# A change to a kernel

A Trainium2 kernel in raw Bass. Each change is traced through the code before it is run; then its result is given, and at the end why.

## The inputs

From the reference program:

~~~python
kernel_name = 'mk_xattn_ffn_d2_seqx_r8_52d185'
~~~

The reference program's inputs, by name, type and shape:

~~~text
x: float32 [4, 256, 256]
ctx_512: float32 [4, 256, 64]
mask_SxS2_bk1: bool [256, 256]
mask_BxS2_bf0: bool [4, 256]
L0_xattn_Wq: float32 [2048, 256]
L0_xattn_w_kc_q: float32 [16, 128, 192]
L0_xattn_w_kc_kv: float32 [16, 128, 64]
L0_xattn_W_qr: float32 [16, 192, 64]
L0_xattn_W_kr: float32 [16, 64, 64]
L0_xattn_Wo: float32 [256, 2048]
L0_ffn_w_fc: float32 [1024, 256]
L0_ffn_w_proj: float32 [256, 1024]
L1_xattn_Wq: float32 [64, 64]
L1_xattn_bq: float32 [64]
L1_xattn_Wk: float32 [64, 64]
L1_xattn_bk: float32 [64]
L1_ffn_w_router: float32 [256]
L1_ffn_b_router: float32 []
L1_ffn_norm1_w: float32 [256]
L1_ffn_wv: float32 [256, 256]
L1_ffn_bv: float32 [256]
L1_ffn_wo: float32 [256, 256]
L1_ffn_norm2_w: float32 [256]
L1_ffn_w_gate: float32 [256, 704]
L1_ffn_w_up: float32 [256, 704]
L1_ffn_w_down: float32 [704, 256]
~~~

## The kernel

This version passes the check below. Parts that the changes do not touch are left out, as marked.

~~~python
from contextlib import ExitStack
import concourse.bass as bass
from concourse import mybir
ALU = mybir.AluOpType
ACT = mybir.ActivationFunctionType
AX = mybir.AxisListType.X
F32 = mybir.dt.float32
F32R = mybir.dt.float32r
BF16 = mybir.dt.bfloat16
U16 = mybir.dt.uint16
U8 = mybir.dt.uint8
ABSMAX = bass.bass_isa.ReduceOp.absmax
P = 128
B, S, D = 4, 256, 256
TOK = B * S
NT = TOK // P
DK = D // P
H, K, DC, DCQ, R = 16, 128, 64, 192, 64
PAIRS = H // 2
RT = 2 * DCQ // P
CH = 512
FF0 = 4 * D
FT0 = FF0 // P
FF1 = 704
FT1 = -(-FF1 // P)
HK1 = 64
FP8_MAX = 448.0
# ... lines 28 to 41 stand in the diff
W8_PIECES = 2 * DK * FF0 // PIECE
C_WQ = 0
C_KCQ = C_WQ + 2 * D
C_KCKV = C_KCQ + 2 * DCQ
C_WO = C_KCKV + 2 * DC
# ... lines 47 to 50 left out
A_ID = 0
A_CT = A_ID + P
A_ST = A_CT + S
# ... lines 54 to 61 left out
def build(nc, x, ctx_t, ctx_n, blob, const_a, const_b, wq1_t, wk1_t, attn_mask, key_mask,
          w_fc_t, w_proj_t, small, w_router, wv_t, wo, w_gate, w_up, w_down, out):
    with ExitStack() as ctx:
        def sb(name, shape, dt=F32):
            return ctx.enter_context(nc.sbuf_tensor(name, shape, dt))
        def sem(name):
            return ctx.enter_context(nc.semaphore(name))
        xs = sb("xs", [P, NT, D])
        xn = sb("xn", [P, NT, D])
# ... lines 71 to 77 stand in the diff
        wkvo = sb("wkvo", [P, PAIRS, D])
        prob = [sb(f"prob_{i}", [P, 2, S]) for i in range(PROBS)]
        probT = [sb(f"probT_{i}", [P, 2, S]) for i in range(2)]
        negmax = sb("negmax", [P, 2, 2])
        rsum = sb("rsum", [P, PROBS, 2])
        rinv = sb("rinv", [P, PROBS, 2])
        ctxn = prob[PROBS - 1][:].rearrange("p a s -> p (a s)").rearrange("p (t d) -> p t d", t=NT)
        cT = sb("cT", [P, PAIRS, TOK])
# ... lines 86 to 90 left out
        stats = sb("stats", [P, NT, 6])
# ... lines 92 to 104 left out
        pad = ca[:, A_CT:A_CT + P]
        ones = ca[:, A_ST:A_ST + P]
        wcol = sb("wcol", [P, 1])
        wdiag = sb("wdiag", [P, 2])
        ws = sb("ws", [P, 2])
        wsi = sb("wsi", [P, 2])
        wsi20 = sb("wsi20", [P, 2])
        spread = sb("spread", [P, 3, NT])
# ... lines 113 to 117 left out
        with ExitStack() as loop_only:
            def part(name, shape, dt=F32R):
                return loop_only.enter_context(nc.sbuf_tensor(name, shape, dt))
# ... lines 121 to 146 left out
        wst = xn[:].rearrange("p t d -> p (t d)")
        wst2 = ctxT[:].rearrange("p a t -> p (a t)")
# ... lines 149 to 160 left out
        bank = [ctx.enter_context(nc.psum_tensor(f"bank{i}", [P, 512], F32)) for i in range(8)]
        pq, pu, pT, pW = bank[0], bank[2], bank[4], bank[7]
        pS, pV = [bank[1], bank[3]], [bank[5], bank[6]]
# ... lines 164 to 169 left out
        d_wqk1, d_fc, d_pr, d_ffn1, d_wvo, d_out = (sem(n) for n in
# ... lines 171 to 178 left out
        kv_turned, kv_ready, kv_parts, kva_ready = (sem(n) for n in
                                                    ("kv_turned", "kv_ready", "kv_parts", "kva_ready"))
        prep_ready, w1_high, w1_parts = sem("prep_ready"), sem("w1_high"), sem("w1_parts")
        wqk_high, wqk_parts = sem("wqk_high"), sem("wqk_parts")
        wkvo_ready = sem("wkvo_ready")
        turned_high, kv_high = sem("turned_high"), sem("kv_high")
        rot_ready, joined, rope_high = sem("rot_ready"), sem("joined"), sem("rope_high")
        rope_low = sem("rope_low")
        u_high, ctx1_here, q_ready = sem("u_high"), sem("ctx1_here"), sem("q_ready")
        u_ready, u_copied = sem("u_ready"), sem("u_copied")
        scores_ready, max_ready, probs_ready = sem("scores_ready"), sem("max_ready"), sem("probs_ready")
        probsT_ready, probsT_copied = sem("probsT_ready"), sem("probsT_copied")
        sum_turned, normed, pv_ready, cT_copied = sem("sum_turned"), sem("normed"), sem("pv_ready"), sem("cT_copied")
        attn_ready, x1_ready = sem("attn_ready"), sem("x1_ready")
        wmax_ready, wmax_turned, wdiag_ready = sem("wmax_ready"), sem("wmax_turned"), sem("wdiag_ready")
        wmax_here, wscale_ready, wcast_ready, w8_ready = (sem(n) for n in
# ... lines 195 to 214 left out
        ident = ca[:, A_ID:A_ID + P]
# ... lines 216 to 223 left out
        def w8_piece(j):
            half, lo = j // (W8_PIECES // 2), j % (W8_PIECES // 2) * PIECE
            dst = (wfc8, wpr8)[half][:].rearrange("p a b -> p (a b)")
            return half, (wst, wst2)[half][:, lo:lo + PIECE], dst[:, lo:lo + PIECE], \
                bf_m[:].rearrange("p a t -> p (a t)")[:, j % 4 * PIECE:(j % 4 + 1) * PIECE]
# ... lines 229 to 249 left out
        def _(sp):
# ... lines 251 to 261 left out
            sp.dma_start(wst.rearrange("p (k f) -> p k f", k=DK),
                         w_fc_t.rearrange("(k p) f -> p k f", p=P)).then_inc(d_fc, 16)
            sp.wait_ge(kv_ready, 1)
            sp.dma_start(wst2.rearrange("p (k f) -> p k f", k=FT0),
                         w_proj_t.rearrange("(k p) f -> p k f", p=P)).then_inc(d_pr, 16)
# ... lines 267 to 269 left out
            sp.wait_ge(prep_ready, PREPS * PAIRS)
            sp.dma_start(wg, w_gate.rearrange("(k p) f -> p k f", p=P)).then_inc(d_ffn1, 16)
            sp.dma_start(wu, w_up.rearrange("(k p) f -> p k f", p=P)).then_inc(d_ffn1, 16)
            sp.wait_ge(scores_ready, NUNIT * PAIRS)
# ... lines 274 to 292 left out
        def _(pool):
            steps = [0]
            def in_order(ins):
                steps[0] += 1
                ins.then_inc(pool_step, 1)
                pool.wait_ge(pool_step, steps[0])
            def power(n, a, b, o):
                pool.wait_ge(variance_ready, n)
# ... lines 301 to 307 stand in the diff
            def turn_keys(i, tab):
                t = ca[:, tab:tab + S].unsqueeze(1).to_broadcast([P, B, S])
                cv = ctxT[:, i, :].rearrange("p (b s) -> p b s", b=B)
                pool.tensor_tensor(cv, cv, t, ALU.mult).then_inc(kv_turned, 1)
            def join(n, z):
                pool.wait_ge(rot_ready, RT * n + 2 + z)
                low, up, rz = rots(n)
                if z:
                    pool.tensor_tensor(rz[:, 0, :], rz[:, 0, :], rz[:, 1, :], ALU.add).then_inc(joined, 1)
                else:
                    pool.tensor_tensor(low, low, up, ALU.add).then_inc(joined, 1)
            def norm_probs(n):
                pool.wait_ge(sum_turned, n + 1)
                p = prob[n % PROBS]
                pool.tensor_tensor(p[:], p[:], rinv[:, n % PROBS, :].unsqueeze(2).to_broadcast([P, 2, S]),
                                   ALU.mult).then_inc(normed, 1)
            turn_keys(0, A_CT)
            join(0, 0)
            join(0, 1)
            turn_keys(1, A_ST)
# ... lines 328 to 334 stand in the diff
            hd = DC // 2
            for a in range(2):
                pool.tensor_tensor(ka[:, :, a, :], cx[:, :, a, :], cosn[:, a, :].unsqueeze(1).to_broadcast([P, B, DC]),
                                   ALU.mult)
                for lo, other in ((0, hd), (hd, 0)):
                    ins = pool.tensor_tensor(kt[:, :, a, lo:lo + hd], cx[:, :, a, other:other + hd],
                                             sinn[:, a, lo:lo + hd].unsqueeze(1).to_broadcast([P, B, hd]), ALU.mult)
            in_order(ins)
            in_order(pool.tensor_tensor(kv_rows, kv_rows, kt.rearrange("p b a d -> p (b a) d"), ALU.add))
# ... lines 344 to 356 stand in the diff
            for b in range(B):
                mb = mbias[:, 2 * b:2 * b + 2, :]
                kb = ktmp[:, b * S:(b + 1) * S].unsqueeze(1).to_broadcast([P, 2, S])
                in_order(pool.tensor_scalar(mb, mA[:], MASKED, None, ALU.mult))
                ins = pool.tensor_tensor(mb, mb, kb, ALU.add)
            ins.then_inc(mbias_ready, 1)
            pool.wait_ge(d_small, 16)
            pool.wait_ge(rot_ready, ALLQ)
# ... lines 365 to 376 left out
            for t in range(NT):
                pool.tensor_scalar(xn[:, t, :], xs[:, t, :], negmean[:, t:t + 1], xscale[:, t:t + 1],
                                   ALU.add, ALU.mult).then_inc(v_ready, 1)
# ... lines 380 to 386 left out
            pool.tensor_tensor(qk1[:], xs[:], xn[:], ALU.add).then_inc(base_ready, 1)
        @block.scalar
        def _(act):
            def turned_copy(first, dst, done, parts):
                for n, i in enumerate(parts):
                    act.wait_ge(turned, first + n + 1)
                    act.copy(dst[:, i % 2, (i // 2) * CH:(i // 2 + 1) * CH], bank[4 + i][:]).then_inc(done, 1)
            def fold_copy(f, i):
                pW = fold_bank(f, i)
                act.wait_ge(prep_ready, PREPS * f + i + 1)
                if i < 2:
                    for to, src in w1_parts_of(w1[f % 2][0], i, pW):
                        ins = act.copy(to, src)
                    ins.then_inc(w1_high, 1)
                elif i == 2:
                    act.copy(wqk[f % 2][0][:], pW[:, 0:RT * P]).then_inc(wqk_high, 1)
                else:
                    act.copy(wkvo[:, f, :], pW[:, 0:D]).then_inc(wkvo_ready, 1)
# ... lines 405 to 409 left out
            def rope_high_xy(n):
                act.wait_ge(joined, 2 * n + 1)
                if n >= 2:
                    act.wait_ge(u_ready, RT * (n - 2) + 2)
                act.copy(qr[n % 2][0][:, 0:2, :], rots(n)[0]).then_inc(rope_high, 1)
            def rope_high_z(n):
                act.wait_ge(joined, 2 * n + 2)
                if n >= 2:
                    act.wait_ge(u_ready, RT * (n - 2) + 3)
                act.copy(qr[n % 2][0][:, 2, :], rots(n)[2][:, 0, :]).then_inc(rope_high, 1)
            def u_copy(n):
                act.wait_ge(u_ready, RT * (n + 1))
                if n >= 2:
                    act.wait_ge(scores_ready, NUNIT // 2 * (n - 1))
                for h in range(2):
                    lo, hi = h * DC, (h + 1) * DC
                    ins = act.copy(uT[n % 2][lo:hi, h, :], pu[lo:hi, :])
                ins.then_inc(u_high, 1)
            fold_copy(0, 3)
            fold_copy(1, 0)
            rope_high_xy(0)
            rope_high_z(0)
            fold_copy(1, 1)
            act.wait_ge(kv_ready, 1)
            act.copy(kvT[0][:], ktmp[:]).then_inc(kv_high, 1)
            rope_high_xy(1)
# ... lines 436 to 479 stand in the diff
                    act.activation(steps_x[:, t, :], xn[:, t, :], ACT.Abs, scale=2.0 ** 20).then_inc(m_ready, 1)
            def x8T_copies(c):
                act.wait_ge(x8T_ready, c + 1)
                for k in range(DK):
                    act.copy(x8T[:, k, c * CH:(c + 1) * CH],
                             bank[4 + 2 * c + k][:].bitcast(BF16)[:, 0:CH]).then_inc(x8T_copied, 1)
# ... lines 486 to 491 left out
            for i in range(2):
                for c in range(2):
                    n = 2 * i + c
                    act.wait_ge(qk_ready, n + 1)
                    act.activation(proj1[:, i, c * CH:(c + 1) * CH], bank[4 + n][0:HK1, :], ACT.Identity,
                                   bias=sm[0:HK1, M_BQ + i:M_BQ + i + 1]).then_inc(qk_copied, 1)
# ... lines 498 to 501 left out
            for n in range(2 * FT0):
                z_square(n)
                if n in QK_AFTER:
                    b = QK_AFTER.index(n)
                    act.wait_ge(qk_ready, 4 + b + 1)
                    act.activation(qk1[:, 2 * b:2 * b + 2, :].rearrange("p a s -> p (a s)"), bank[4 + b][:], ACT.Copy,
                                   scale=float(HK1) ** -0.5).then_inc(qk_copied, 1)
            act.wait_ge(hscale_ready, 1)
            act.wait_ge(w8_ready, W8_PIECES)
            act.wait_ge(mbias_ready, 1)
            act.wait_ge(z2_ready, 2 * FT0)
            for t in range(NT):
# ... lines 514 to 519 left out
                act.activation(v, r, ACT.Copy, scale=sc[:, 0:1]).then_inc(square_ready, 1)
            for k in range(DK):
                act.wait_ge(vo_ready, k + 1)
                act.activation(wvo[:, k, :], bank[k][:, 0:D], ACT.Copy,
                               scale=sm[:, M_N1 + k:M_N1 + k + 1]).then_inc(vo_copied, 1)
            act.wait_ge(vo_ready, 3)
            act.copy(bvo, bank[2][:, 0:D]).then_inc(vo_copied, 1)
            def softmax(c):
                act.wait_ge(gated_ready, c + 1)
                for t in range(4 * c, 4 * c + 4):
                    act.activation(xn[:, t, :], xn[:, t, :], ACT.Exp, bias=c_m[:, t:t + 1],
                                   accum_out=ssq[:, t:t + 1]).then_inc(soft_ready, 1)
# ... lines 532 to 553 left out
        def _(dve):
            steps = [0]
            def in_order(ins):
                steps[0] += 1
                ins.then_inc(dve_step, 1)
                dve.wait_ge(dve_step, steps[0])
# ... lines 560 to 578 left out
            def w1_low(f, i):
                dve.wait_ge(w1_high, 2 * f + i + 1)
                for (to, src), (high, _) in zip(w1_parts_of(w1[f % 2][1], i, fold_bank(f, i)),
                                                w1_parts_of(w1[f % 2][0], i, fold_bank(f, i))):
                    ins = dve.tensor_tensor(to, src, high.bitcast(F32), ALU.subtract)
                ins.then_inc(w1_parts, 1)
            def wqk_low(f):
                dve.wait_ge(wqk_high, f + 1)
                dve.tensor_tensor(wqk[f % 2][1][:], fold_bank(f, 2)[:, 0:RT * P], wqk[f % 2][0][:].bitcast(F32),
                                  ALU.subtract).then_inc(wqk_parts, 1)
            def turned_low(i):
                dst = (i % 2, slice((i // 2) * CH, (i // 2 + 1) * CH))
# ... lines 591 to 597 left out
            def rope(m):
                n, r = m // RT, m % RT
                low, up, rz = rots(n)
                dve.wait_ge(q_ready, m + 1)
                src = q_bank(m)
                if r == 0:
                    if n >= 2:
                        dve.wait_ge(rope_low, 2 * n - 1)
                    dve.tensor_tensor(tokens(low[:, 0, :]), tokens(src[:]), angles(cosq, 0), ALU.mult)
                    ins = dve.tensor_tensor(tokens(low[:, 1, :]), tokens(src[:]), angles(sinq, 0), ALU.mult)
                elif r == 1:
                    dve.tensor_tensor(tokens(up[:, 0, :]), tokens(src[:]), angles(sinq, 1), ALU.mult)
                    ins = dve.tensor_tensor(tokens(up[:, 1, :]), tokens(src[:]), angles(cosq, 1), ALU.mult)
                else:
                    if n >= 2:
                        dve.wait_ge(rope_low, 2 * n)
                    dve.tensor_tensor(tokens(rz[:, 0, :]), tokens(src[:]), angles(cosq, 2), ALU.mult)
                    for lo, to in ((0, DC), (DC, 0)):
                        ins = dve.tensor_tensor(tokens(rz[to:to + DC, 1, :]), tokens(src[lo:lo + DC, :]),
                                                angles(sinq, 2, lo, lo + DC), ALU.mult)
                ins.then_inc(rot_ready, 1)
            def rope_lows(n, half):
                dve.wait_ge(rope_high, 2 * n + half + 1)
                r = slice(0, 2) if half == 0 else slice(2, 3)
                src = rots(n)[0] if half == 0 else rots(n)[2][:, 0:1, :]
                dve.tensor_tensor(qr[n % 2][1][:, r, :], src, qr[n % 2][0][:, r, :].bitcast(F32),
                                  ALU.subtract).then_inc(rope_low, 1)
# ... lines 625 to 633 left out
            dve.tensor_copy(ident16[:], ident).then_inc(ident16_ready, 1)
# ... lines 635 to 642 left out
            def u_low(n):
                dve.wait_ge(u_high, n + 1)
                for h in range(2):
                    lo, hi, other = h * DC, (h + 1) * DC, (1 - h) * DC
                    ins = dve.tensor_tensor(uT[n % 2][other:other + DC, h, :], pu[lo:hi, :],
                                            uT[n % 2][lo:hi, h, :].bitcast(F32), ALU.subtract)
                ins.then_inc(u_copied, 1)
# ... lines 650 to 655 left out
            rope(4)
            rope_lows(0, 1)
            dve.wait_ge(kv_turned, 2)
            dve.tensor_tensor(ktmp[:], ctxT[:, 0, :], ctxT[:, 1, :], ALU.add).then_inc(kv_ready, 1)
            w1_low(1, 1)
            dve.wait_ge(kv_high, 1)
            dve.tensor_tensor(kvT[1][:], ktmp[:], kvT[0][:].bitcast(F32), ALU.subtract).then_inc(kv_parts, 1)
            u_low(0)
# ... lines 664 to 734 stand in the diff
            dve.tensor_scalar(negmean[:], mean, -1.0, None, ALU.mult)
            dve.tensor_tensor(spread[:, 0, :], spread[:, 0, :], mean, ALU.subtract)
            in_order(dve.tensor_tensor(spread[:, 1, :], mean, spread[:, 1, :], ALU.subtract))
            in_order(dve.tensor_tensor(spread[:, 2, :], spread[:, 0, :], spread[:, 1, :], ALU.max))
            newton(2, rstd)
            in_order(dve.tensor_tensor(spread[:, 0, :], spread[:, 2, :], rstd[:], ALU.mult))
            dve.tensor_reduce(pad[:, 0:1], spread[:, 0, :], AX, ALU.max).then_inc(pad_ready, 1)
# ... lines 742 to 744 left out
            dve.tensor_scalar(cast[:, 0:1], sc[:, 4:5], FP8_MAX * 1e-6, row0, ALU.max, ALU.mult).then_inc(cast_ready, 1)
# ... lines 746 to 748 left out
            dve.wait_ge(w8_ready, W8_PIECES)
            dve.tensor_scalar(xscale[:], rstd[:], sc[:, 3:4], None, ALU.mult).then_inc(inv_ready, 1)
            for t in range(NT):
# ... lines 752 to 754 left out
                dve.scalar_tensor_tensor(out=x8[:, t, :], in0=steps_x[:, t, :], scalar=1.5 * 2.0 ** 14, in1=xn[:, t, :],
                                         op0=ALU.max, op1=ALU.subtract).then_inc(x8_ready, 1)
            for n in range(2 * FT0):
                c, ft = n // FT0, n % FT0
                dve.wait_ge(z_ready, n + 1)
                dve.tensor_scalar(relu[:, ft, c * CH:(c + 1) * CH], bank[n % 4][:], 0.0, 0.0, ALU.max, ALU.max,
                                  accum_out=zmax[:, n:n + 1]).then_inc(z_copied, 1)
            dve.wait_ge(z_copied, 2 * FT0)
            dve.wait_ge(everywhere, 1)
            dve.tensor_reduce(pad[:, 0:1], zmax[:], AX, ALU.max).then_inc(pad_ready, 1)
# ... lines 765 to 775 left out
            dve.tensor_scalar(cast[:, 2:3], sc[:, 6:7], ws[:, 1:2], row0, ALU.mult, ALU.mult).then_inc(cast_ready, 1)
            dve.wait_ge(everywhere, 2)
            dve.tensor_copy(sc[:, 0:3], bank[3][:, 0:3]).then_inc(hscale_ready, 1)
# ... lines 779 to 785 left out
            half = NT // 2
# ... lines 787 to 875 left out
            for n in range(2 * FT1):
# ... lines 877 to 886 left out
                if n == 4:
                    dve.wait_ge(d_router, 16)
                    for t in range(NT):
                        ins = dve.scalar_tensor_tensor(out=wst2[:, t * D:(t + 1) * D], in0=xn[:, t, :], scalar=1.0,
                                                       in1=wr[:], op0=ALU.mult, op1=ALU.mult,
                                                       accum_out=score[:, t:t + 1])
# ... lines 893 to 895 left out
                if 0 <= t:
                    dve.wait_ge(base_ready, 1)
                    dve.tensor_tensor(atbuf(t), atbuf(t), qk1[:, t, :], ALU.add).then_inc(base_added, 1)
# ... lines 899 to 905 left out
        def _(pe):
# ... lines 907 to 916 left out
                pe.matmul(o, a[0], b[1], start=False, stop=False)
                return pe.matmul(o, a[1], b[0], start=False, stop=stop)
            def prep(f, i):
                if i == 0:
                    pe.wait_ge(d_blob[f % NBLOB], 16 * (f // NBLOB + 1))
# ... lines 922 to 933 stand in the diff
                    o = pW[:, 0:2 * DCQ].rearrange("p (u h n) -> p u h n", u=2, h=2)
                    for h in range(2):
                        ins = pe.matmul(o[:, :, h, :], w_view(f, C_WQ, D)[:, h, i * P:(i + 1) * P],
                                        w_view(f, C_KCQ, DCQ)[:, h, :].rearrange("p (u n) -> p u n", u=2),
                                        start=True, stop=True)
                elif i == 2:
# ... lines 940 to 948 left out
            def latent_q(m):
                f, c, r = m // QSTEPS, m % QSTEPS // RT, m % RT
                if m % QSTEPS == 0:
                    pe.wait_ge(w1_parts, 2 * f + 2)
                if m in (0, RT):
                    pe.wait_ge(turned_copied, 2 * c + 2)
                if m > QSTEPS:
                    pe.wait_ge(rot_ready, m)
                elif m == QSTEPS:
                    pe.wait_ge(rot_ready, 1)
                for k in range(DK):
                    ins = product(q_bank(m)[:], [w[:, k, r * P:(r + 1) * P] for w in w1[f % 2]],
                                  [w[:, k, c * CH:(c + 1) * CH] for w in xnT], k == 0, k == DK - 1)
                ins.then_inc(q_ready, 1)
            def latent_u(n, r):
                f = n // 2
                pe.wait_ge(rope_low, 2 * n + r // 2 + 1)
                if r == 0:
                    pe.wait_ge(wqk_parts, f + 1)
                    if n:
# ... lines 969 to 977 stand in the diff
                else:
                    pe.wait_ge(rot_ready, 2 + n)
                for st in range(2):
                    at = (b % 2) * S + st * P
                    for i in range(2):
# ... lines 983 to 990 stand in the diff
                else:
                    pe.wait_ge(rot_ready, QSTEPS)
                for lt in range(2):
                    for st in range(2):
# ... lines 995 to 1013 stand in the diff
            turn(0, lambda t: xn[:, t, :], norm_ready, 0, (0, 1))
            prep(0, 2)
            turn(0, lambda t: xn[:, t, :], norm_ready, 0, (2, 3))
            for m in range(RT):
                latent_q(m)
            prep(0, 3)
            prep(1, 0)
            for m in range(RT, QSTEPS):
                latent_q(m)
            prep(1, 1)
            for r in range(RT):
# ... lines 1025 to 1083 stand in the diff
                pe.wait_ge(cast_ready, n)
                pe.matmul(bank[n + 1][:, 0:w], ones, cast[:, 0:w], start=True, stop=True).then_inc(everywhere, 1)
            def turn_x8(c):
                for t in range(4 * c, 4 * c + 4):
                    pe.wait_ge(x8_ready, t + 1)
                    for k in range(DK):
                        ins = pe.transpose(bank[4 + 2 * c + k][:].bitcast(BF16)[:, t % 4 * P:(t % 4 + 1) * P],
# ... lines 1091 to 1113 left out
            pe.wait_ge(w8_ready, W8_PIECES)
# ... lines 1115 to 1235 left out
    cut = P - HALF
# ... lines 1237 to 1264 left out
~~~

## The check

Each version is built for the chip and then run in the instruction-level simulator with its race detector on. The run must end, and the outputs must be finite and agree with the reference within bounds. A version can fail by a data race, a semaphore race, a deadlock, NaN or inf, wrong values, a read of memory that it has not written, or a refusal by the build. The simulator fills memory that was never written with NaN and refuses most reads of bytes that still belong to an earlier tile. The race detector takes semaphore waits and drains, with what follows from them, as order. Queue order serves between TensorE's matmuls and transposes, except in the row-tile case below; on another engine it does not order a compute instruction's write after an earlier compute instruction's read, whatever the distance. It also counts as data races, when nothing orders them, two engines on one PSUM bank and 32-partition quadrant, reads included; two matmuls from different row tiles of one tiling mode into one bank and quadrant; and two Pool instructions in which different Q7 cores both read or both write the same 16 partitions, the cores being counted from each operand's start partition. A wait on an engine's compute instruction covers its earlier compute instructions. Most reads of SBUF or PSUM bytes last written under another tensor's name are refused, padding included.

## Change 1, to the kernel above

~~~diff
--- before.py
+++ after.py
@@ -28,14 +28,30 @@
 MASKED = -1.5e38
 NUNIT = 2 * B
 SLOTS = 12
-OUT_BANK = (0, 7, 2, 1, 3, 4, 5, 6)
-EARLY = 3
+OUT_BANK = (0, 7, 2, 1)
+AHEAD = 4
 PREPS = 4
 PROBS = 3
 QK_AFTER = (4, 6, 11, 13)
 QSTEPS = 2 * RT
 ALLQ = PAIRS * QSTEPS
 GROUPS = 2 * PAIRS
+STEP = SLOTS // 2
+UNIT_AT = {0: 0, 1: 1, 3: 2, 4: 3}
+TURN_AFTER = 3
+CONTEXT_AT = 17
+LAST = STEP * (GROUPS - 1) + CONTEXT_AT + 3
+LAST_PAIR = SLOTS * PAIRS
+PREP_AT = (1, 5, 7, 11)
+def unit_at(s):
+    n, k = s // STEP - 2, UNIT_AT.get(s % STEP)
+    return 4 * n + k if k is not None and 0 <= n < GROUPS else None
+def batch_at(s):
+    n, late = divmod(s - CONTEXT_AT, STEP // 2)
+    return n if late == 0 and 0 <= n < B * PAIRS else None
+def last_pair_at(s):
+    n, late = divmod(s - LAST_PAIR - 7, STEP // 2)
+    return n if late == 0 and 0 <= n < B else None
 HALF = DCQ // 2
 Q_BANK = (0, 1, 3, 4, 5, 6)
 PIECE = 512
@@ -71,7 +87,7 @@
         ca = sb("ca", [P, CA])
         cb = sb("cb", [P, CB])
         ctxT = sb("ctxT", [P, 2, TOK])
-        kva = sb("kva", [P, (2 * NT + 1) * DC])
+        kva = sb("kva", [P, NT, DC])
         ktmp = sb("ktmp", [P, TOK])
         blobs = sb("blobs", [P, NBLOB * BLOB])
         wb = [blobs[:, i * BLOB:(i + 1) * BLOB] for i in range(NBLOB)]
@@ -301,7 +317,6 @@
                 pool.tensor_tensor(o, a, b, ALU.pow).then_inc(power_ready, 1)
             in_order(pool.memset(minus_half[:], -0.5))
             pool.memset(cast[:], 0.0)
-            in_order(pool.memset(kva[:], 0.0))
             power(1, c_ve[:], minus_half[:], c_y[:])
             pool.wait_ge(d_ca, 16)
             pool.wait_ge(d_ctx, 32)
@@ -328,7 +343,7 @@
             join(1, 0)
             kt = bf_m[:].rearrange("p a t -> p (a t)").bitcast(F32)[:, 0:NT * DC].rearrange("p (b a d) -> p b a d", b=B, a=2)
             cx = ctxn.rearrange("p (b a) d -> p b a d", b=B)
-            kv_rows = kva[:, DC:].rearrange("p (t d) -> p t d", t=NT)[:, :, 0:DC]
+            kv_rows = kva[:]
             ka = kv_rows.rearrange("p (b a) d -> p b a d", b=B)
             cosn = ca[:, A_CN:A_CN + 2 * DC].rearrange("p (a d) -> p a d", a=2)
             sinn = ca[:, A_SN:A_SN + 2 * DC].rearrange("p (a d) -> p a d", a=2)
@@ -344,13 +359,12 @@
             pool.memset(ones, 1.0)
             pool.memset(pad, 0.0).then_inc(kva_ready, 1)
             join(1, 1)
-            for it in range(1, PAIRS + 1):
-                for slot in range(SLOTS):
-                    m = QSTEPS * it + slot // 2
-                    if 2 <= slot <= NUNIT + 1:
-                        norm_probs(NUNIT * (it - 1) + slot - 2)
-                    if slot % 2 == 1 and m < ALLQ and m % RT:
-                        join(m // RT, m % RT - 1)
+            for s in range(SLOTS, LAST + 1):
+                m = s // 2
+                if unit_at(s - 1) is not None:
+                    norm_probs(unit_at(s - 1))
+                if s % 2 == 1 and m < ALLQ and m % RT:
+                    join(m // RT, m % RT - 1)
             pool.wait_ge(d_mask, 32)
             in_order(pool.tensor_scalar(ktmp[:].rearrange("p (b s) -> p b s", b=B), mK[:], MASKED, None,
                                         ALU.mult))
@@ -436,44 +450,44 @@
             u_copy(0)
             fold_copy(1, 2)
             fold_copy(1, 3)
-            for it in range(1, PAIRS + 1):
-                f, g = it, it - 1
-                for slot in range(SLOTS):
-                    m = QSTEPS * it + slot // 2
-                    if 4 <= slot <= NUNIT + 3:
-                        n = NUNIT * g + slot - 4
-                        act.wait_ge(probsT_ready, n + 1)
-                        if n >= 2:
-                            act.wait_ge(pv_ready, n - 1)
-                        act.copy(probT[n % 2][:].rearrange("p a s -> p (a s)"), pT[:]).then_inc(probsT_copied, 1)
-                    if 1 <= slot <= NUNIT:
-                        n = NUNIT * g + slot - 1
-                        act.wait_ge(max_ready, n + 1)
-                        if n >= PROBS:
-                            act.wait_ge(probsT_ready, n - PROBS + 1)
-                        elif n == PROBS - 1:
-                            act.wait_ge(kva_ready, 1)
-                        for st in range(2):
-                            ins = act.activation(prob[n % PROBS][:, st, :], pS[n % 2][:, st * S:(st + 1) * S], ACT.Exp,
-                                                 bias=negmax[:, n % 2, st:st + 1],
-                                                 accum_out=rsum[:, n % PROBS, st:st + 1])
-                        ins.then_inc(probs_ready, 1)
-                    if slot % 2 == 0 and m < ALLQ and m % RT == 2:
-                        rope_high_xy(m // RT)
-                    if slot % 2 == 0 and m < ALLQ + RT and m % RT == 0:
-                        rope_high_z(m // RT - 1)
-                    if slot % 2 == 1 and m % RT == 1 and m // RT - 1 < GROUPS:
-                        u_copy(m // RT - 1)
-                    if f + 1 < PAIRS and slot in (2, 4, 6, 8):
-                        fold_copy(f + 1, slot // 2 - 1)
-                    if 3 <= it < 3 + W8_PIECES // 2 and slot in (0, 11):
-                        j = 2 * (it - 3) + slot // 11
-                        half, src, _, step = w8_piece(j)
-                        act.wait_ge(wscale_ready, 1)
-                        if j >= 4:
-                            act.wait_ge(w8_ready, j - 3)
-                        act.activation(step, src, ACT.Abs, scale=wsi20[:, half:half + 1])
-                        act.activation(src, src, ACT.Copy, scale=wsi[:, half:half + 1]).then_inc(wcast_ready, 1)
+            for s in range(SLOTS, LAST + 1):
+                m, f, slot = s // 2, s // SLOTS, s % SLOTS
+                n = unit_at(s - TURN_AFTER - 1)
+                if n is not None:
+                    act.wait_ge(probsT_ready, n + 1)
+                    if n >= 2:
+                        act.wait_ge(pv_ready, n // 2)
+                    act.copy(probT[n % 2][:].rearrange("p a s -> p (a s)"), pT[:]).then_inc(probsT_copied, 1)
+                n = unit_at(s)
+                if n is not None:
+                    act.wait_ge(max_ready, n + 1)
+                    if n >= PROBS:
+                        act.wait_ge(probsT_ready, n - PROBS + 1)
+                    elif n == PROBS - 1:
+                        act.wait_ge(kva_ready, 1)
+                    for st in range(2):
+                        ins = act.activation(prob[n % PROBS][:, st, :], pS[n % 2][:, st * S:(st + 1) * S], ACT.Exp,
+                                             bias=negmax[:, n % 2, st:st + 1],
+                                             accum_out=rsum[:, n % PROBS, st:st + 1])
+                    ins.then_inc(probs_ready, 1)
+                if s % 2 == 0 and m < ALLQ and m % RT == 2:
+                    rope_high_xy(m // RT)
+                if s % 2 == 0 and m < ALLQ + RT and m % RT == 0:
+                    rope_high_z(m // RT - 1)
+                if s % 2 == 1 and m % RT == 1 and m // RT - 1 < GROUPS:
+                    u_copy(m // RT - 1)
+                if slot - 1 in PREP_AT and f + 1 < PAIRS:
+                    fold_copy(f + 1, PREP_AT.index(slot - 1))
+                if slot == 0 and 2 <= f < PAIRS:
+                    fold_copy(f, 3)
+                if 3 <= f < 3 + W8_PIECES // 2 and slot in (5, 11):
+                    j = 2 * (f - 3) + slot // 11
+                    half, src, _, step = w8_piece(j)
+                    act.wait_ge(wscale_ready, 1)
+                    if j >= 4:
+                        act.wait_ge(w8_ready, j - 3)
+                    act.activation(step, src, ACT.Abs, scale=wsi20[:, half:half + 1])
+                    act.activation(src, src, ACT.Copy, scale=wsi[:, half:half + 1]).then_inc(wcast_ready, 1)
             def step_sizes(c):
                 for t in range(4 * c, 4 * c + 4):
                     act.wait_ge(v_ready, t + 1)
@@ -664,71 +678,78 @@
             rope_lows(1, 0)
             rope(5)
             wqk_low(1)
-            for it in range(1, PAIRS + 1):
-                f, g = it, it - 1
-                for slot in range(SLOTS):
-                    m = QSTEPS * it + slot // 2
-                    if 1 <= slot <= NUNIT:
-                        n = NUNIT * g + slot - 1
-                        dve.wait_ge(scores_ready, n + 1)
-                        if n >= 2:
-                            dve.wait_ge(probs_ready, n - 1)
-                        dve.tensor_reduce(negmax[:, n % 2, :], pS[n % 2][:].rearrange("p (a s) -> p a s", a=2), AX, ALU.max,
-                                          negate=True).then_inc(max_ready, 1)
-                    if 2 <= slot <= NUNIT + 1:
-                        n = NUNIT * g + slot - 2
-                        dve.wait_ge(probs_ready, n + 1)
-                        dve.reciprocal(rinv[:, n % PROBS, :], rsum[:, n % PROBS, :]).then_inc(sum_turned, 1)
-                    if slot % 2 == 0 and m % RT == 2 and m // RT - 1 < GROUPS:
-                        u_low(m // RT - 1)
-                    if slot % 2 == 0 and m < ALLQ:
-                        rope(m)
-                    if slot % 2 == 1 and m < ALLQ and m % RT == 2:
-                        rope_lows(m // RT, 0)
-                    if slot % 2 == 1 and m < ALLQ + RT and m % RT == 0:
-                        rope_lows(m // RT - 1, 1)
-                    if slot >= 5 and slot % 2 == 1 and (slot - 5) // 2 < B:
-                        b = (slot - 5) // 2
-                        dve.wait_ge(pv_ready, NUNIT * g + 2 * b + 2)
-                        dve.tensor_copy(cT[:, g, b * S:(b + 1) * S], pV[b % 2][:, 0:S]).then_inc(cT_copied, 1)
-                    if f + 1 < PAIRS and slot in (2, 4):
-                        w1_low(f + 1, slot // 2 - 1)
-                    if f + 1 < PAIRS and slot == 6:
-                        wqk_low(f + 1)
-                    if it == 1 and slot == 10:
-                        dve.wait_ge(d_fc, 16)
-                        dve.wait_ge(kva_ready, 1)
-                        dve.tensor_reduce(pad[:, 0:1], wst, AX, ALU.max, apply_absolute_value=True)\
-                            .then_inc(wmax_ready, 1)
-                    if it == 1 and slot == 11:
-                        dve.wait_ge(d_pr, 16)
-                        dve.tensor_reduce(pad[:, 1:2], wst2, AX, ALU.max, apply_absolute_value=True)\
-                            .then_inc(wmax_ready, 1)
-                    if it == 2 and slot == 10:
-                        dve.wait_ge(wmax_turned, 1)
-                        in_order(dve.tensor_reduce(wcol[:], pW[:, 0:P], AX, ALU.max))
-                        dve.tensor_scalar(wdiag[:], ident[:, 0:2], wcol[:], None, ALU.mult).then_inc(wdiag_ready, 1)
-                    if it == 3 and slot == 0:
-                        dve.wait_ge(wmax_here, 1)
-                        in_order(dve.tensor_scalar(ws[:], pW[:, P:P + 2], 1.0 / FP8_MAX, 1e-6, ALU.mult, ALU.max))
-                        in_order(dve.reciprocal(wsi[:], ws[:]))
-                        dve.tensor_scalar(wsi20[:], wsi[:], 2.0 ** 20, None, ALU.mult).then_inc(wscale_ready, 1)
-                    if 3 <= it < 4 + W8_PIECES // 2 and slot in (1, 3):
-                        j = 2 * (it - 3) - (slot == 1)
-                        if 0 <= j < W8_PIECES:
-                            _, src, dst, step = w8_piece(j)
-                            dve.wait_ge(wcast_ready, j + 1)
-                            in_order(dve.scalar_tensor_tensor(out=src, in0=step, scalar=1.5 * 2.0 ** 14, in1=src,
-                                                              op0=ALU.max, op1=ALU.subtract))
-                            dve.scalar_tensor_tensor(out=dst, in0=step, scalar=1.5 * 2.0 ** 14, in1=src,
-                                                     op0=ALU.max, op1=ALU.subtract).then_inc(w8_ready, 1)
-            for t in range(NT):
-                dve.wait_ge(attn_ready, t + 1)
-                dve.tensor_tensor(xs[:, t, :], bank[OUT_BANK[t]][:, 0:D], xs[:, t, :], ALU.add).then_inc(x1_ready, 1)
-                dve.wait_ge(x1_ready, t + 1)
-                dve.bn_stats(stats[:, t, :], xs[:, t, :])
-                dve.tensor_reduce(spread[:, 0, t:t + 1], xs[:, t, :], AX, ALU.max)
-                ins = dve.tensor_reduce(spread[:, 1, t:t + 1], xs[:, t, :], AX, ALU.min)
+            def x1_tiles(i):
+                t = 2 * i
+                dve.wait_ge(attn_ready, i + 1)
+                dve.tensor_tensor(xs[:, t:t + 2, :].rearrange("p t d -> p (t d)"), bank[OUT_BANK[i]][:],
+                                  xs[:, t:t + 2, :].rearrange("p t d -> p (t d)"), ALU.add).then_inc(x1_ready, 1)
+                dve.wait_ge(x1_ready, i + 1)
+                for a in range(2):
+                    dve.bn_stats(stats[:, t + a, :], xs[:, t + a, :])
+                dve.tensor_reduce(spread[:, 0, t:t + 2], xs[:, t:t + 2, :], AX, ALU.max)
+                return dve.tensor_reduce(spread[:, 1, t:t + 2], xs[:, t:t + 2, :], AX, ALU.min)
+            for s in range(SLOTS, LAST + 1):
+                m, f, slot = s // 2, s // SLOTS, s % SLOTS
+                n = unit_at(s)
+                if n is not None:
+                    dve.wait_ge(scores_ready, n + 1)
+                    if n >= 2:
+                        dve.wait_ge(probs_ready, n - 1)
+                    dve.tensor_reduce(negmax[:, n % 2, :], pS[n % 2][:].rearrange("p (a s) -> p a s", a=2), AX, ALU.max,
+                                      negate=True).then_inc(max_ready, 1)
+                n = unit_at(s - 1)
+                if n is not None:
+                    dve.wait_ge(probs_ready, n + 1)
+                    dve.reciprocal(rinv[:, n % PROBS, :], rsum[:, n % PROBS, :]).then_inc(sum_turned, 1)
+                if s % 2 == 0 and m < ALLQ:
+                    rope(m)
+                if s % 2 == 0 and m % RT == 2 and m // RT - 1 < GROUPS:
+                    u_low(m // RT - 1)
+                if s % 2 == 1 and m < ALLQ and m % RT == 2:
+                    rope_lows(m // RT, 0)
+                if s % 2 == 1 and m < ALLQ + RT and m % RT == 0:
+                    rope_lows(m // RT - 1, 1)
+                if f + 1 < PAIRS and slot - 2 in PREP_AT[:2]:
+                    w1_low(f + 1, PREP_AT.index(slot - 2))
+                if f + 1 < PAIRS and slot - 2 == PREP_AT[2]:
+                    wqk_low(f + 1)
+                n = batch_at(s)
+                if n is not None:
+                    g, b = n // B, n % B
+                    dve.wait_ge(pv_ready, n + 1)
+                    dve.tensor_copy(cT[:, g, b * S:(b + 1) * S], pV[b % 2][:, 0:S]).then_inc(cT_copied, 1)
+                if f == 1 and slot == 9:
+                    dve.wait_ge(d_fc, 16)
+                    dve.wait_ge(kva_ready, 1)
+                    dve.tensor_reduce(pad[:, 0:1], wst, AX, ALU.max, apply_absolute_value=True)\
+                        .then_inc(wmax_ready, 1)
+                if f == 2 and slot == 3:
+                    dve.wait_ge(d_pr, 16)
+                    dve.tensor_reduce(pad[:, 1:2], wst2, AX, ALU.max, apply_absolute_value=True)\
+                        .then_inc(wmax_ready, 1)
+                if f == 2 and slot == 10:
+                    dve.wait_ge(wmax_turned, 1)
+                    in_order(dve.tensor_reduce(wcol[:], pW[:, 0:P], AX, ALU.max))
+                    dve.tensor_scalar(wdiag[:], ident[:, 0:2], wcol[:], None, ALU.mult).then_inc(wdiag_ready, 1)
+                if f == 2 and slot == 11:
+                    dve.wait_ge(wmax_here, 1)
+                    in_order(dve.tensor_scalar(ws[:], pW[:, P:P + 2], 1.0 / FP8_MAX, 1e-6, ALU.mult, ALU.max))
+                    in_order(dve.reciprocal(wsi[:], ws[:]))
+                    dve.tensor_scalar(wsi20[:], wsi[:], 2.0 ** 20, None, ALU.mult).then_inc(wscale_ready, 1)
+                if 3 <= f < 4 + W8_PIECES // 2 and slot in (1, 7):
+                    j = 2 * (f - 3) - (slot == 1)
+                    if 0 <= j < W8_PIECES:
+                        _, src, dst, step = w8_piece(j)
+                        dve.wait_ge(wcast_ready, j + 1)
+                        in_order(dve.scalar_tensor_tensor(out=src, in0=step, scalar=1.5 * 2.0 ** 14, in1=src,
+                                                          op0=ALU.max, op1=ALU.subtract))
+                        dve.scalar_tensor_tensor(out=dst, in0=step, scalar=1.5 * 2.0 ** 14, in1=src,
+                                                 op0=ALU.max, op1=ALU.subtract).then_inc(w8_ready, 1)
+                i = last_pair_at(s - 2)
+                if i is not None:
+                    ins = x1_tiles(i)
+            x1_tiles(B - 2)
+            ins = x1_tiles(B - 1)
             in_order(ins)
             aggregate(2)
             mean = mv[:, :, 0]
@@ -922,12 +943,12 @@
                 pW = fold_bank(f, i)
                 if i == 0 and f:
                     pe.wait_ge(wkvo_ready, f)
-                    if f == 4:
-                        pe.wait_ge(wscale_ready, 1)
                 elif i in (1, 2) and f:
                     pe.wait_ge(w1_parts, 2 * f + i)
                 elif i == 3 and f:
                     pe.wait_ge(wqk_parts, f + 1)
+                    if f == 3:
+                        pe.wait_ge(wscale_ready, 1)
                 elif i == 3:
                     pe.wait_ge(turned_copied, 4)
                 if i < 2:
@@ -969,9 +990,8 @@
                         pe.wait_ge(u_copied, n)
                 product(pu[:], [w[:, r * P:(r + 1) * P] for w in wqk[f % 2]],
                         [w[:, r, :] for w in qr[n % 2]], r == 0, r == RT - 1).then_inc(u_ready, 1)
-            def scores(g, k):
-                b, h = k // 2, k % 2
-                n = NUNIT * g + k
+            def scores(n):
+                g, b, h = n // NUNIT, n % NUNIT // 2, n % 2
                 pe.wait_ge(u_copied, 2 * g + b // 2 + 1)
                 if n >= 2:
                     pe.wait_ge(probs_ready, n - 1)
@@ -983,8 +1003,7 @@
                         ins = pe.matmul(pS[n % 2][:, st * S:(st + 1) * S], uT[b // 2][:, h, at:at + P],
                                         kvT[i][:, b * S:(b + 1) * S], start=(i == 0), stop=(i == 1))
                 ins.then_inc(scores_ready, 1)
-            def turn_probs(g, k):
-                n = NUNIT * g + k
+            def turn_probs(n):
                 pe.wait_ge(normed, n + 1)
                 if n:
                     pe.wait_ge(probsT_copied, n)
@@ -995,19 +1014,36 @@
                         ins = pe.transpose(pT[:, lt * S + st * P:lt * S + (st + 1) * P],
                                            prob[n % PROBS][:, st, lt * P:(lt + 1) * P], ident)
                 ins.then_inc(probsT_ready, 1)
-            def context(g, k):
-                b, h = k // 2, k % 2
-                n = NUNIT * g + k
-                pe.wait_ge(probsT_copied, n + 1)
-                if h == 0 and B * g + b >= 2:
-                    pe.wait_ge(cT_copied, B * g + b - 1)
+            def context(n):
+                b = n % B
+                pe.wait_ge(probsT_copied, 2 * n + 2)
+                if n >= 2:
+                    pe.wait_ge(cT_copied, n - 1)
                 for lt in range(2):
-                    ins = pe.matmul(pV[b % 2][:, 0:S], kva[:, (2 * (2 * b + lt) + 1 - h) * DC:(2 * (2 * b + lt) + 1 - h) * DC + P],
-                                    probT[n % 2][:, lt, :], start=(h == 0 and lt == 0), stop=(h == 1 and lt == 1))
+                    for h in range(2):
+                        ins = pe.matmul(pV[b % 2][h * DC:(h + 1) * DC, 0:S], kva[:, 2 * b + lt, :], probT[h][:, lt, :],
+                                        start=(lt == 0), stop=(lt == 1))
                 ins.then_inc(pv_ready, 1)
             def project(t, f):
-                return pe.matmul(bank[OUT_BANK[t]][:, 0:D], cT[:, f, t * P:(t + 1) * P], wkvo[:, f, :],
-                                 start=(f == 0), stop=(f == PAIRS - 1))
+                return pe.matmul(bank[OUT_BANK[t // 2]][:, t % 2 * D:(t % 2 + 1) * D], cT[:, f, t * P:(t + 1) * P],
+                                 wkvo[:, f, :], start=(f == 0 and t % 2 == 0), stop=(f == PAIRS - 1 and t % 2 == 1))
+            def project_ahead(n):
+                t, f = n // (PAIRS - 1), n % (PAIRS - 1)
+                if f == 0:
+                    pe.wait_ge(cT_copied, B * (PAIRS - 1) + t // 2 + 1 - B)
+                if n == 0:
+                    pe.wait_ge(rot_ready, ALLQ)
+                    pe.wait_ge(wkvo_ready, PAIRS)
+                if f == 0 and t == 4:
+                    pe.wait_ge(u_copied, GROUPS)
+                if f == 0 and t == 6:
+                    pe.wait_ge(probs_ready, NUNIT * PAIRS - 1)
+                project(t, f)
+            def project_last(i):
+                pe.wait_ge(cT_copied, B * (PAIRS - 1) + i + 1)
+                for t in (2 * i, 2 * i + 1):
+                    ins = project(t, PAIRS - 1)
+                ins.then_inc(attn_ready, 1)
             prep(0, 0)
             prep(0, 1)
             pe.wait_ge(d_ca, 16)
@@ -1025,59 +1061,50 @@
                 latent_u(0, r)
             prep(1, 2)
             prep(1, 3)
-            for it in range(1, PAIRS + 1):
-                f, g = it, it - 1
-                for slot in range(SLOTS):
-                    m = QSTEPS * it + slot // 2
-                    if 1 <= slot <= NUNIT:
-                        if it == 1 and slot == 1:
-                            pe.wait_ge(kv_parts, 1)
-                        scores(g, slot - 1)
-                    if slot % 2 == 0 and m < ALLQ:
-                        latent_q(m)
-                    if slot % 2 == 1 and m // RT - 1 < GROUPS:
-                        n = m // RT - 1
-                        if m % RT == 0:
-                            latent_u(n, 0)
-                        elif m % RT == 1:
-                            latent_u(n, 1)
-                            latent_u(n, 2)
-                    if it == PAIRS and 1 <= slot:
-                        for n in range(2 * slot - 2, min(2 * slot, EARLY * (PAIRS - 1))):
-                            t, pair = n // (PAIRS - 1), n % (PAIRS - 1)
-                            if n == 0:
-                                pe.wait_ge(cT_copied, B * (PAIRS - 1))
-                                pe.wait_ge(rot_ready, ALLQ)
-                                pe.wait_ge(wkvo_ready, PAIRS)
-                            if t == 2:
-                                pe.wait_ge(u_copied, 2 * PAIRS)
-                            project(t, pair)
-                    if 4 <= slot <= NUNIT + 3:
-                        if it == 1 and slot == 4:
-                            pe.wait_ge(kva_ready, 1)
-                        context(g, slot - 4)
-                    if f + 1 < PAIRS and slot in (1, 3, 5, 7):
-                        prep(f + 1, (slot - 1) // 2)
-                    if it == 2 and slot == 9:
-                        pe.wait_ge(wmax_ready, 2)
-                        pe.wait_ge(wkvo_ready, it + 2)
-                        pe.transpose(pW[:, 0:P], pad, ident).then_inc(wmax_turned, 1)
-                    if it == 2 and slot == 11:
-                        pe.wait_ge(wdiag_ready, 1)
-                        pe.matmul(pW[:, P:P + 2], ones, wdiag[:], start=True, stop=True).then_inc(wmax_here, 1)
-                    if 3 <= slot <= NUNIT + 2:
-                        turn_probs(g, slot - 3)
-            pe.wait_ge(wkvo_ready, PAIRS)
-            for t in range(NT):
-                pe.wait_ge(cT_copied, B * (PAIRS - 1) + t // 2 + 1)
-                if t == EARLY:
-                    pe.wait_ge(probs_ready, NUNIT * PAIRS)
-                    pe.wait_ge(probsT_copied, NUNIT * PAIRS)
-                for f in range(PAIRS):
-                    if t >= EARLY or f == PAIRS - 1:
-                        ins = project(t, f)
-                ins.then_inc(attn_ready, 1)
-            pe.wait_ge(x1_ready, NT)
+            for s in range(SLOTS, LAST + 1):
+                m, f, slot = s // 2, s // SLOTS, s % SLOTS
+                if unit_at(s) is not None:
+                    if unit_at(s) == 0:
+                        pe.wait_ge(kv_parts, 1)
+                    scores(unit_at(s))
+                if s % 2 == 0 and m < ALLQ:
+                    latent_q(m)
+                if s % 2 == 1 and m // RT - 1 < GROUPS:
+                    n = m // RT - 1
+                    if m % RT == 0:
+                        latent_u(n, 0)
+                    elif m % RT == 1:
+                        latent_u(n, 1)
+                        latent_u(n, 2)
+                if f == 3 and slot == 0:
+                    prep(3, 3)
+                if slot in PREP_AT and f + 1 < PAIRS and (f, slot) != (2, 11):
+                    prep(f + 1, PREP_AT.index(slot))
+                if f == 2 and slot == 10:
+                    pe.wait_ge(wmax_ready, 2)
+                    pe.wait_ge(wqk_parts, f + 2)
+                    pe.transpose(pW[:, 0:P], pad, ident).then_inc(wmax_turned, 1)
+                if f == 2 and slot == 11:
+                    pe.wait_ge(wdiag_ready, 1)
+                    pe.matmul(pW[:, P:P + 2], ones, wdiag[:], start=True, stop=True).then_inc(wmax_here, 1)
+                if s >= LAST_PAIR:
+                    for n in range(AHEAD * (s - LAST_PAIR), AHEAD * (s - LAST_PAIR + 1)):
+                        if n < 6 * (PAIRS - 1):
+                            project_ahead(n)
+                if s > LAST - AHEAD:
+                    for n in range(AHEAD * (s - LAST + AHEAD - 1), AHEAD * (s - LAST + AHEAD)):
+                        if n < 2 * (PAIRS - 1):
+                            project_ahead(6 * (PAIRS - 1) + n)
+                if last_pair_at(s) is not None:
+                    project_last(last_pair_at(s))
+                if batch_at(s) is not None:
+                    if batch_at(s) == 0:
+                        pe.wait_ge(kva_ready, 1)
+                    context(batch_at(s))
+                if unit_at(s - TURN_AFTER) is not None:
+                    turn_probs(unit_at(s - TURN_AFTER))
+            project_last(B - 1)
+            pe.wait_ge(x1_ready, B)
             def largest_everywhere(n, w):
                 pe.wait_ge(pad_ready, n)
                 pe.transpose(bank[n - 1][:, 0:P], pad, ident).then_inc(turned_max, 1)
~~~

### Trace

1. Diff in order.
 - Constants: `OUT_BANK = (0, 7, 2, 1)`, `AHEAD = 4`, `STEP = 6`, `LAST = 6*15+17+3 = 110`, `LAST_PAIR = 96`, plus `unit_at`, `batch_at`, `last_pair_at`.
 - `kva` shrinks from 17*64 to 8*64 floats. Its memset and an `in_order` go; `kv_rows = kva[:]`.
 - Pool loop: steps `s`; touches `normed`, `joined`.
 - ACT loop: new places for the probT copy, exp, folds and w8; `pv_ready` is waited at `n // 2`.
 - DVE loop: `x1_tiles` on pairs of tiles, `u_low` after `rope`, moved weight-scale steps.
 - PE: `scores(n)`, `turn_probs(n)`, `context(n)` with 64-partition outputs, `project` with two tiles per bank, `project_ahead`, `project_last`, `prep(3, 3)` moved; final wait `x1_ready, B`.

2. Sizes. ALLQ = 8*6 = 48, GROUPS = 16, units 64, batches 32. `unit_at` gives unit 0 at s=12, 1 at 13, 2 at 15, 3 at 16, 4 at 18, 63 at 106. `batch_at` gives 0 at 17, 1 at 20, 31 at 110. `turn_probs` runs 3 steps after its unit and the ACT copy 4 steps after, so the last ones fall at 109 and 110. `range(SLOTS, LAST + 1)` covers all.

3. kva. Does anything read unwritten bytes? `ka` views all 8 tiles of 64, and both `a` halves are written by the loop before `in_order(... kt ...)`. `kva_ready` comes later on Pool, and `context` waits on it at batch 0. The removed `in_order` also followed the `cast` memset. Later `in_order` waits and `kva_ready`, which DVE awaits before its wmax reduce, cover `cast` before DVE writes it.

4. Context values. Previously h=0 took the slice at (2t+1)*64, which is kv then zeros, so h=0 filled partitions 0:64. Now `pV[b % 2][h * DC:(h + 1) * DC, 0:S]` puts h=0 there and h=1 at 64:128. Unit 2n+h lies in `probT[h]`. The operand gives M=64 and K=128.
 Does the h=1 `start` clear h=0's bits? The Trainium skill's PSUM page makes the zero region the bank times the quadrants written: 0-1 for h=0, 2-3 for h=1. They are disjoint, so interleaving over `lt` keeps both sums. Both are one full row tile and different column tiles, so queue order serves. A 64-wide column tile at partition 64 is a legal column start.

5. probT reuse. Unit 2 overwrites `probT[0]`, last read by context 0; it waits `pv_ready` 1. Unit 3 waits 1, unit 4 waits 2, unit 63 waits 31. All are the right counts. `context(n)` waits `cT_copied` n-1, which frees bank 5 or 6 from batch n-2. For n below 2 the old q contents of banks 5 and 6 matter: `turn_probs(0)` already waited `rot_ready, QSTEPS` on PE.

6. Deadlock over first steps. s=12: scores(0), max, exp(0), latent_q(6). s=13: DVE reciprocal of unit 0 follows ACT s=12, and Pool norms it. s=15: turn(0) needs normed 1. s=16: ACT copies unit 0, exp(3) needs probsT_ready 1 from s=15, and turn(1) on PE needs that copy. s=17: ACT's first action copies unit 1, PE context(0) needs probsT_copied 2, DVE copies cT last. Pool join(2,1) needs rot_ready 9 from rope(8) at DVE s=16. ACT rope_high_z(2) at s=18 needs joined 6. No back edge.

7. u path. For group n: latent_u at s=6n+7 and 6n+9, u_copy at 6n+9, u_low at 6n+10, scores at 6n+12. `u_copy` waits scores_ready 4(n-1), the last reader of that uT. Moving `u_low` behind `rope` is harmless: rope needs only q_ready of the same even step, issued before any wait on u_copied.

8. Preps. For f=1: prep(2,0) s=13, fold s=14, w1_low s=15, prep(2,1) s=17, fold s=18, w1_low s=19, prep(2,2) s=19 waiting w1_parts 6, fold s=20, wqk_low s=21, prep(2,3) s=23, fold s=24. At s=19 DVE reaches w1_low without needing PE past scores(5). prep(3,0) at s=25 waits wkvo_ready 3, raised by ACT at s=24. The last is prep(7,3) at s=83, folded at s=84.
 Buffer reuse: fold(f+1,2) writes `wqk[(f+1)%2]`, last read by latent_u(2f-1) at s=12f+3; its prep comes at 12f+7 on PE, so the prep_ready wait covers it.

9. Weight maxima in bank 7. At s=34 PE waits wmax_ready 2 (DVE s=21 and s=27) and wqk_parts 4 (DVE s=33). DVE reduces at s=34; PE's second matmul at s=35 waits wdiag_ready, so it does not meet that read. `prep(3,3)` at s=36 waits wscale_ready, raised by DVE at s=35, after ws was read from pW. At s=35 PE issues that matmul before context, but it waits only for `wdiag_ready`, raised by DVE at s=34, so DVE's cT copy ahead of its `wmax_here` wait does not block.

10. w8. ACT f=3..6, slots 5 and 11, gives j=0..7. DVE slots 7 and next 1 give j=0 at s=43 up to j=7 at s=85. For j=4, w8_ready 1 frees the step slice. All eight pieces are processed.

11. Projection. Can `start` lose a sum? Tile 2i, f=0 clears the whole bank's bits; tile 2i+1 starts only after tile 2i's seven terms, finds its columns clear and overwrites. Both f=7 terms then add.
 Banks: 0 waits rot_ready 48; 7 waits wkvo_ready 8; 2 waits u_copied 16 (u_low(15) at s=100, needed at 103); 1 waits probs_ready 63, i.e. unit 62, while unit 63 sits in bank 3.
 cT counts: 25 + t//2 covers pair 6, e.g. 28 for t=6, met at s=98.

12. Tail. project_last 0, 1, 2 fall at s=103, 106, 109 and wait cT_copied 29, 30, 31 (DVE s=101, 104, 107). Ahead terms finish at s=99, 102, 106, and for tiles 6 and 7 at s=107..110. x1_tiles(0) and (1) run at s=105 and 108, then (2) and (3) after the loop. attn_ready and x1_ready reach 4, as `x1_ready, B` asks. The bank operand is [P,512], the flattened xs pair is [P,512], and the reduce gives [P,2] for `t:t+2`. Statistics wait `x1_ready`, and the final `in_order(ins)` covers the rest.

13. Removed PE waits on the last probs_ready and probsT_copied: project_last(3) waits cT_copied 32, which implies pv_ready 32, probsT_copied 64 and probs_ready 64. Later use of banks 3 to 6 is thus ordered.

14. Unseen lines: SP's blob waits, `fold_bank`, and any other waiter on x1_ready, attn_ready or pv_ready are left out; nothing printed contradicts the new counts.

15. Weighing: no fault was found. The riskiest new access is the odd tile's first product into a shared bank, closed by `start=(f == 0 and t % 2 == 0)` with the in-order tile sequence; next is the half-height context output, closed by its separate quadrants. The forecast is a pass.

Verdict before the run: it passes the check (chance of passing: 79 in 100).

### Result

The version passed the check. It also gave the right result on a Trainium2 chip.

## Why change 1 passed

A near version deadlocked:

~~~text
DeadlockException: Deadlock detected!
simulate(): machine quiescent with 41 timeline(s) still parked — deadlock:
  core 0 I-1099: parked on SemWait { wait: SyncWait { sync_type: semaphore, id: 124, ant_name: Some("qk_ready"), wait_mode: sem_ge_imm, wait_value: Some(1), wait_reg: None }, receive_overhead_ns: 8 }
  core 0 I-2141: parked on SemWait { wait: SyncWait { sync_type: semaphore, id: 157, ant_name: Some("x1_ready"), wait_mode: sem_ge_imm, wait_value: Some(4), wait_reg: None }, receive_overhead_ns: 7 }
[cut]
~~~

From that version to this one:

~~~diff
--- before.py
+++ after.py
@@ -749,4 +749,5 @@
                 if i is not None:
                     ins = x1_tiles(i)
+            x1_tiles(B - 2)
             ins = x1_tiles(B - 1)
             in_order(ins)
~~~

The easiest place to break is the tail of the last pair. `last_pair_at(s - 2)` gives 0 at s=105 and 1 at s=108; 2 would need s=111, but `LAST` is 110. The loop therefore handles only tiles pairs 0 and 1, and `x1_tiles(B - 2)` after it supplies pair 2 before `ins = x1_tiles(B - 1)`.

Each call increments `x1_ready` once and then runs `dve.wait_ge(x1_ready, i + 1)`. With all four calls the count reaches 4, which meets both that wait at i=3 and `pe.wait_ge(x1_ready, B)`.

The near version lacks only `x1_tiles(B - 2)`. Its calls are i=0, 1, 3, so the count stops at 3 and the value 4 never comes. The message shows I-2141 parked on `x1_ready` with wait value 4. It does not name the engine: DVE's own wait and PE's wait both ask for 4. The park on `qk_ready` is likely downstream, since the later PE work follows PE's wait. The rule, that a wait for 4 needs four increments, comes from the code and the message.

The trace in hindsight. The forecast was right. Step 12 decided it: it put `x1_tiles(0)` and `(1)` at s=105 and 108, `(2)` and `(3)` after the loop, and counted `x1_ready` to 4. The near run fails on exactly that count.

Step 7 has false words: "rope needs only q_ready of the same even step, issued before any wait on u_copied". For r=0 and r=2 with n>=2, `rope` also waits `rope_low`. On PE `scores(unit_at(s))`, which waits `u_copied`, stands before `latent_q(m)`. The move still holds: at s=6n+10 those scores ask for `u_copied` n, raised at 6n+4, and `rope_low` 2n+2 is raised at 6n+7.

Step 14 left unseen waiters open; the pass settles them for the simulator, and the reported chip run gave the right result.

To carry over. When a software-pipelined loop is rescheduled so that a per-item step runs only at some trips, list which items fall inside the last trip and which are left for the tail, and compare the semaphore's total increments with its largest wait.
